# A change to a kernel

A Trainium2 kernel in Tile. Each change is traced through the code before it is run; then its result is given, and at the end why.

## The inputs

The reference program's inputs, by name, type and shape:

~~~text
x: float32 [8, 256, 256]
ctx_1024: float32 [8, 120, 256]
g_xattn: float32 [1]
g_ffn: float32 [1]
L0_xattn_w_q: float32 [256, 1024]
L0_xattn_w_kv: float32 [256, 2048]
L0_xattn_w_out: float32 [1024, 256]
L0_xattn_b_out: float32 [256]
L0_ffn_W1: float32 [8, 1024, 256]
L0_ffn_W2: float32 [8, 256, 1024]
L0_ffn_Wr: float32 [8, 256]
~~~

## The kernel

This version passes the check below. Lines that stand in the diff are not repeated here, as marked.

~~~python
from contextlib import ExitStack
import concourse.bass as bass
import concourse.tile as tile
from concourse import mybir
from concourse.bass import ds, ts
from concourse.masks import make_identity
from concourse._compat import with_exitstack
F32 = mybir.dt.float32
I32 = mybir.dt.int32
AF = mybir.ActivationFunctionType
ALU = mybir.AluOpType
AX = mybir.AxisListType
P = 128
B, N, D = 8, 256, 256
M = 120
HEADS, DH = 16, 64
INNER = HEADS * DH
E, DFF = 8, 1024
T = B * N
NBLK = T // P
GB = 4
GT = GB * P
NG = NBLK // GB
DC = D // P
IC = INNER // P
FC = DFF // P
# ... lines 27 to 35 stand in the diff
@with_exitstack
def tile_gated_xattn_moe(
    ctx: ExitStack,
    tc: tile.TileContext,
    x: bass.AP,
    ctxT: bass.AP,
    g_xattn: bass.AP,
    g_ffn: bass.AP,
    w_q: bass.AP,
    w_kv: bass.AP,
    w_out: bass.AP,
    b_out: bass.AP,
    w1T: bass.AP,
    w2T: bass.AP,
    wrT: bass.AP,
    out: bass.AP,
):
# ... lines 53 to 72 stand in the diff
    wkv_sb = part(6, 0, DC, 2 * INNER)
    wq_sb = part(7, 0, DC, INNER)
    wo_sb = part(7, DC * INNER, IC, D)
    ident = const.tile([P, P], F32, name="ident")
    make_identity(nc, ident)
    eps_t = const.tile([P, 1], F32, name="eps_t")
    nc.vector.memset(eps_t, LN_EPS)
    rank = const.tile([P, E], F32, name="rank")
    for e in range(E):
        nc.vector.memset(rank[:, e : e + 1], float(E - e))
    before = const.tile([P, P], F32, name="before")
    nc.gpsimd.memset(before, 1.0)
    nc.gpsimd.affine_select(
        before, before, [[1, P]], ALU.is_gt, 0.0, base=0, channel_multiplier=-1
    )
    ones = const.tile([P, P], F32, name="ones")
    nc.gpsimd.memset(ones, 1.0)
    tally = const.tile([P, NBLK + 1, E], F32, name="tally")
    nc.vector.memset(tally[:, 0, :], 0.0)
    first_row = const.tile([P, E], F32, name="first_row")
    for e in range(E):
        nc.vector.memset(first_row[:, e : e + 1], float(e * T))
    number = const.tile([P, NBLK], I32, name="number")
    nc.gpsimd.iota(number, [[P, NBLK]], base=0, channel_multiplier=1)
    empty = const.tile([P, XW], F32, name="empty")
    nc.vector.memset(empty, 0.0)
    nc.gpsimd.iota(empty[:, XID : XID + 1].bitcast(I32), [[0, 1]], base=T, channel_multiplier=1)
    wr_sb = const.tile([P, DC, E], F32, name="wr_sb")
    tg = const.tile([P, 2], F32, name="tg")
    bias_sb = const.tile([P, D], F32, name="bias_sb")
    def layer_norm(xb, rows, tag):
        st = small.tile([P, 2, nc.vector.BN_STATS_DIM], F32, tag="st", name=f"st_{tag}")
        mv = small.tile([P, 2, nc.vector.BN_AGGR_DIM], F32, tag="mv", name=f"mv_{tag}")
        for i in range(2):
# ... lines 107 to 114 stand in the diff
                ALU.subtract, ALU.mult,
            )
    def turned(dst, rows, tag):
        tr = ps_tr.tile([P, DC, 2, P], F32, tag="tr", name=f"lnT_{tag}")
        for i in range(2):
            for c in range(DC):
# ... lines 121 to 127 stand in the diff
            for c in range(DC):
                nc.tensor.matmul(
                    lg[:, i, :],
                    lhsT=xn2T[:, c, ts(i, P)],
                    rhs=wr_sb[:, c, :],
                    start=(c == 0),
                    stop=(c == DC - 1),
                )
        def t3(tag):
            return small.tile([P, GB, E], F32, tag=tag, name=f"{tag}_{g}")
        def t2(tag):
            return small.tile([P, GB], F32, tag=tag, name=f"{tag}_{g}")
        def wide(t):
            return t.unsqueeze(2).to_broadcast([P, GB, E])
        rank3 = rank.unsqueeze(1).to_broadcast([P, GB, E])
        def pick(p, which):
            m = t2(f"m{which}")
            nc.vector.tensor_reduce(m, p, AX.X, ALU.max)
            sc = t3(f"sc{which}")
            nc.vector.tensor_tensor(sc, p, wide(m), ALU.is_equal)
            nc.vector.tensor_tensor(sc, sc, rank3, ALU.mult)
            s = t2(f"s{which}")
            nc.vector.tensor_reduce(s, sc, AX.X, ALU.max)
            oh = t3(f"oh{which}")
            nc.vector.tensor_tensor(oh, sc, wide(s), ALU.is_equal)
            return m, oh
        lmax = t2("lmax")
        nc.vector.tensor_reduce(lmax, lg, AX.X, ALU.max)
        p = t3("p")
        nc.vector.tensor_tensor(p, lg, wide(lmax), ALU.subtract)
        nc.scalar.activation(p, p, AF.Exp)
        m1, oh1 = pick(p, 1)
        p2 = t3("p2")
        nc.vector.tensor_scalar(p2, oh1, -2.0, None, ALU.mult)
        nc.vector.tensor_tensor(p2, p2, p, ALU.add)
        m2, oh2 = pick(p2, 2)
        both = t3("both")
        nc.vector.tensor_tensor(both, oh1, oh2, ALU.add)
        for i in range(GB):
            n = g * GB + i
            nc.vector.tensor_tensor(
# ... lines 169 to 175 stand in the diff
        def t2(tag):
            return small.tile([P, GB], F32, tag=tag, name=f"{tag}_{g}")
        def wide(t):
            return t.unsqueeze(2).to_broadcast([P, GB, E])
        pp = ps_mm.tile([P, 512], F32, tag="mm", name=f"pp_{g}")
        nc.tensor.matmul(
            pp[:, : GB * E],
            lhsT=before,
            rhs=both.rearrange("p n e -> p (n e)"),
            start=True,
            stop=False,
        )
        nc.tensor.matmul(
            pp[:, : GB * E],
            lhsT=ones,
            rhs=tally[:, ts(g, GB), :].rearrange("p n e -> p (n e)"),
            start=False,
            stop=True,
        )
        den = t2("den")
        nc.vector.tensor_tensor(den, m1, m2, ALU.add)
        rden = t2("rden")
        nc.vector.reciprocal(rden, den)
        nc.vector.tensor_scalar(rden, rden, tg[:, 1:2], None, ALU.mult)
        nc.vector.tensor_tensor(both, both, p, ALU.mult)
        nc.vector.tensor_tensor(rows[:, :, D : D + E], both, wide(rden), ALU.mult)
        nc.vector.tensor_copy(
            rows[:, :, XID : XID + 1].bitcast(I32), number[:, ts(g, GB)].unsqueeze(2)
        )
        place = t3("place")
# ... lines 206 to 212 stand in the diff
            nc.vector.tensor_tensor(oh, oh, place, ALU.mult)
            slot = small.tile([P, GB], I32, tag=f"slot{which}", name=f"slot{which}_{g}")
            with nc.allow_low_precision("row numbers under 2**24, exact"):
                nc.vector.tensor_reduce(slot, oh, AX.X, ALU.add)
            for i in range(GB):
                send = nc.gpsimd.indirect_dma_start(
                    out=routed[:, :],
                    out_offset=bass.IndirectOffsetOnAxis(ap=slot[:, i : i + 1], axis=0),
                    in_=rows[:, i, :],
                    in_offset=None,
                )
                for other in sends:
# ... lines 225 to 496 stand in the diff
            allow_small_or_imprecise_dtypes=True,
        )
        nc.vector.tensor_scalar(at, at, upto[:, E - 1 : E], None, ALU.add)
        past = small.tile([P, FULLS, E], F32, tag="past", name="past", bufs=1)
        skipped = small.tile([P, FULLS, E], F32, tag="skipped", name="skipped", bufs=1)
        shape = [P, FULLS, E]
        nc.vector.tensor_tensor(
            past,
            upto.unsqueeze(1).to_broadcast(shape),
            at.unsqueeze(2).to_broadcast(shape),
            ALU.is_le,
        )
        nc.vector.tensor_tensor(
            skipped, past, full.unsqueeze(1).to_broadcast(shape), ALU.mult
        )
        expert = row("expert", FULLS)
        nc.vector.tensor_reduce(expert, past, AX.X, ALU.add)
        expert_i = row("expert_i", FULLS, I32)
        nc.vector.tensor_copy(expert_i, expert)
        before_it = row("before_it", FULLS)
        nc.vector.tensor_reduce(before_it, skipped, AX.X, ALU.add)
        nc.vector.tensor_tensor(before_it, at, before_it, ALU.subtract)
        nc.vector.tensor_scalar(before_it, before_it, float(P), None, ALU.mult)
        nc.vector.scalar_tensor_tensor(
            expert, expert, float(T), before_it, ALU.mult, ALU.add
# ... lines 522 to 643 stand in the diff
    import concourse.tile as _tile
    from concourse import mybir as _mybir
    from concourse.bass_utils import run_bass_kernel_spmd as _run
    a = {name: _np.asarray(v) for name, v in inputs.items()}
    laid_out = {
        "x": a["x"].reshape(T, D),
        "ctxT": a["ctx_1024"].reshape(B * M, D).transpose(1, 0),
        "g_xattn": a["g_xattn"],
        "g_ffn": a["g_ffn"],
        "w_q": a["L0_xattn_w_q"],
        "w_kv": a["L0_xattn_w_kv"],
        "w_out": a["L0_xattn_w_out"],
        "b_out": a["L0_xattn_b_out"],
        "w1T": a["L0_ffn_W1"].transpose(0, 2, 1),
        "w2T": a["L0_ffn_W2"].transpose(0, 2, 1),
        "wrT": a["L0_ffn_Wr"].transpose(1, 0),
    }
    nc = _bacc.Bacc("TRN2", target_bir_lowering=False, num_devices=1)
    arrays, args = {}, []
    for name, v in laid_out.items():
        v = _np.ascontiguousarray(v)
        arrays[f"in_{name}_dram"] = v
        args.append(
            nc.dram_tensor(
                f"in_{name}_dram", v.shape, _mybir.dt.from_np(v.dtype), kind="ExternalInput"
            ).ap()
        )
    args.append(
        nc.dram_tensor(
            "out_0_dram", (T, D), _mybir.dt.from_np(_np.dtype("float32")), kind="ExternalOutput"
        ).ap()
    )
    with _tile.TileContext(nc) as tc:
        tile_gated_xattn_moe(tc, *args)
    r = _run(nc, [arrays], core_ids=[0])
    return r.results[0]["out_0_dram"].reshape(B, N, D)
~~~

## The check

Each version is built for the chip and then run in the instruction-level simulator with its race detector on. The run must end, and the outputs must be finite and agree with the reference within bounds. A version can fail by a data race, a semaphore race, a deadlock, NaN or inf, wrong values, a read of memory that it has not written, or a refusal by the build. The simulator fills memory that was never written with NaN and refuses most reads of bytes that still belong to an earlier tile. Tile gives a tile its slot at its first write; tiles of one tag take their slots in the order in which the code first writes them, while other ready work may be reordered; a deadlock over slots is found when the kernel is built.

## Change 1, to the kernel above

~~~diff
--- before.py
+++ after.py
@@ -27,9 +27,9 @@
 XW = 272
 XID = D + E
 SLAB = 2 * D * DFF // P
-LASTS = E
-FULLS = 2 * NBLK - 1
-SURE = FULLS - (E - 1)
+FULLS = 29
+SURE = 16
+SPARE = 9
 NOWHERE = E * T
 LN_EPS = 1e-5
 QK_SCALE = DH**-0.5
@@ -53,20 +53,25 @@
     nc = tc.nc
     const = ctx.enter_context(tc.tile_pool(name="const", bufs=1))
     small = ctx.enter_context(tc.tile_pool(name="small", bufs=2))
-    ps_big = ctx.enter_context(
-        tc.tile_pool(name="ps_big", bufs=2, space=bass.MemoryType.PSUM)
-    )
+    late = ctx.enter_context(tc.tile_pool(name="late", bufs=1))
+    fp = ctx.enter_context(tc.tile_pool(name="ffn", bufs=2))
     ps_tr = ctx.enter_context(
         tc.tile_pool(name="ps_tr", bufs=2, space=bass.MemoryType.PSUM)
     )
-    ps_mm = ctx.enter_context(
-        tc.tile_pool(name="ps_mm", bufs=2, space=bass.MemoryType.PSUM)
+    attention = ExitStack()
+    ap = attention.enter_context(tc.tile_pool(name="attn", bufs=2))
+    ps_big = attention.enter_context(
+        tc.tile_pool(name="ps_big", bufs=1, space=bass.MemoryType.PSUM)
+    )
+    ps_mm = attention.enter_context(
+        tc.tile_pool(name="ps_mm", bufs=4, space=bass.MemoryType.PSUM)
     )
     routed = tc.dram_tile([E * T + P, XW], F32, name="routed")
     acc = tc.dram_tile([T + P, D], F32, name="acc")
     w_sb = const.tile([P, E, SLAB], F32, name="w_sb")
     def part(e, off, a, b):
         return w_sb[:, e, ds(off, a * b)].rearrange("p (a b) -> p a b", b=b)
+    oT_sb = [part(3, i * IC * N, IC, N) for i in range(2)]
     v_sb = [w_sb[:M, 4, ts(i, INNER)] for i in range(2)]
     pT_sb = part(4, 2 * INNER, 8, N)[:M]
     qT_sb = [part(5, i * IC * N, IC, N) for i in range(2)]
@@ -107,8 +112,8 @@
             nc.vector.bn_stats(st[:, i, :], xb[:, i, :])
             nc.vector.bn_aggr(mv[:, i, :], st[:, i, :])
         rstd = small.tile([P, 2], F32, tag="rstd", name=f"rstd_{tag}")
-        nc.scalar.activation(rstd, mv[:, :, 1], AF.Ln, bias=eps_t)
-        nc.scalar.activation(rstd, rstd, AF.Exp, scale=-0.5)
+        nc.scalar.activation(rstd, mv[:, :, 1], AF.Sqrt, bias=eps_t)
+        nc.vector.reciprocal(rstd, rstd)
         for i in range(2):
             nc.vector.tensor_scalar(
                 rows[i], xb[:, i, :], mv[:, i, 0:1], rstd[:, i : i + 1],
@@ -121,7 +126,8 @@
                 nc.tensor.transpose(tr[:, c, i, :], rows[i][:, ts(c, P)], ident)
         nc.vector.tensor_copy(dst, tr.rearrange("p c n t -> p c (n t)"))
     sends = []
-    def router(g, xn2T):
+    firsts = []
+    def router(g, xn2T, ps_mm):
         pl = ps_mm.tile([P, 512], F32, tag="mm", name=f"pl_{g}")
         lg = pl[:, : GB * E].rearrange("p (n e) -> p n e", e=E)
         for i in range(GB):
@@ -169,7 +175,21 @@
                 tally[:, n + 1, :], tally[:, n, :], both[:, i, :], ALU.add
             )
         return oh1, oh2, both, p, m1, m2
-    def places(g, rows, picked):
+    base = const.tile([P, E], F32, name="base")
+    def count(n, pool):
+        pc = pool.tile([P, 512], F32, tag="mm", name=f"pc_{n}")
+        nc.tensor.matmul(
+            pc[:, :E], lhsT=ones, rhs=tally[:, n, :], start=True, stop=True
+        )
+        return pc[:, :E]
+    bump = const.tile([P, E], F32, name="bump")
+    def fill_firsts():
+        nc.vector.tensor_scalar(
+            bump, count((NG - 1) * GB, ps_mm), -1.0, float(P), ALU.mult, ALU.add
+        )
+        nc.vector.tensor_scalar(bump, bump, 0.0, None, ALU.max)
+        nc.vector.tensor_tensor(base, bump, first_row, ALU.add)
+    def places(g, rows, picked, ps_mm):
         oh1, oh2, both, p, m1, m2 = picked
         def t3(tag):
             return small.tile([P, GB, E], F32, tag=tag, name=f"{tag}_{g}")
@@ -206,7 +226,7 @@
         nc.vector.tensor_tensor(
             place,
             pp[:, : GB * E].rearrange("p (n e) -> p n e", e=E),
-            first_row.unsqueeze(1).to_broadcast([P, GB, E]),
+            (first_row if g < NG - 1 else base).unsqueeze(1).to_broadcast([P, GB, E]),
             ALU.add,
         )
         for which, oh in enumerate((oh1, oh2)):
@@ -225,272 +245,282 @@
                     tc.declare_no_dep(
                         send.ins, other.ins, reason="each row of a list is sent once"
                     )
+                for first in firsts:
+                    tc.declare_no_dep(
+                        send.ins, first.ins, reason="rows behind those of the first tiles"
+                    )
                 sends.append(send)
-    with tc.tile_pool(name="attn", bufs=2) as ap:
-        ctxT_sb = ap.tile([P, DC, B * M], F32, name="ctxT_sb", bufs=1)
-        x_v = x.rearrange("(n p) d -> p n d", p=P)
-        acc_v = acc[:T, :].rearrange("(n p) d -> p n d", p=P)
-        ctx_v = ctxT.rearrange("(c p) t -> p c t", p=P)
-        wkv_v = w_kv.rearrange("(c p) f -> p c f", p=P)
-        wq_v = w_q.rearrange("(c p) f -> p c f", p=P)
-        HI = INNER // 2
-        def load_x(b):
-            xb = ap.tile([P, 2, D], F32, tag="x", name=f"x_{b}", bufs=4)
-            nc.sync.dma_start(xb, x_v[:, ts(b, 2), :])
-            return xb
-        def load_expert(e):
-            nc.sync.dma_start(
-                part(e, 0, DC, DFF), w1T[e].rearrange("(c p) f -> p c f", p=P)
-            )
-            nc.sync.dma_start(
-                part(e, DC * DFF, FC, D), w2T[e].rearrange("(c p) d -> p c d", p=P)
-            )
-        for i, src in enumerate((g_xattn, g_ffn)):
-            nc.gpsimd.dma_start(tg[:, i : i + 1], src.partition_broadcast(P))
-        nc.gpsimd.dma_start(bias_sb, b_out.partition_broadcast(P))
-        nc.gpsimd.dma_start(wr_sb, wrT.rearrange("(c p) e -> p c e", p=P))
-        xs = {}
-        nc.sync.dma_start(ctxT_sb[:, :, : 2 * M], ctx_v[:, :, : 2 * M])
-        xs[0] = load_x(0)
-        nc.scalar.dma_start(wkv_sb[:, :, :HI], wkv_v[:, :, :HI])
-        for h in range(2):
-            nc.sync.dma_start(wq_sb[:, :, ts(h, HI)], wq_v[:, :, ts(h, HI)])
-        for h in range(1, 4):
-            nc.scalar.dma_start(wkv_sb[:, :, ts(h, HI)], wkv_v[:, :, ts(h, HI)])
-        nc.sync.dma_start(ctxT_sb[:, :, 2 * M :], ctx_v[:, :, 2 * M :])
-        for b in range(1, 4):
-            xs[b] = load_x(b)
-        nc.sync.dma_start(wo_sb, w_out.rearrange("(c p) d -> p c d", p=P))
-        for e in range(E):
-            nc.sync.dma_start(
-                routed[ts(e, T), :].rearrange("(n p) w -> p n w", p=P),
-                empty.unsqueeze(1).to_broadcast([P, NBLK, XW]),
-            )
-        nc.sync.dma_start(routed[ds(NOWHERE, P), :], empty)
-        nc.sync.dma_start(acc[ds(T, P), :], empty[:, :D])
-        for e in range(4):
-            load_expert(e)
-        nc.scalar.activation(tg, tg, AF.Tanh)
-        nc.vector.tensor_scalar(bias_sb, bias_sb, tg[:, 0:1], None, ALU.mult)
-        def norm_x(b):
-            xn = [
-                ap.tile([P, D], F32, tag="xn", name=f"xn_{b}_{i}", bufs=2) for i in range(2)
-            ]
-            layer_norm(xs[b], xn, f"a{b}")
-            nc.gpsimd.tensor_tensor(
-                xs[b], xs[b], bias_sb.unsqueeze(1).to_broadcast([P, 2, D]), ALU.add
-            )
-            return xn
-        kTs = {}
-        def project_k(b, h):
-            if h == 0:
-                kTs[b] = ap.tile([P, IC, M], F32, tag="kT", name=f"kT_{b}")
-            pk = ps_mm.tile([P, 512], F32, tag="mm", name=f"pk_{b}_{h}")
-            for i in range(4):
-                for c in range(DC):
-                    nc.tensor.matmul(
-                        pk[:, ts(i, M)],
-                        lhsT=wkv_sb[:, c, ts(4 * h + i, P)],
-                        rhs=ctxT_sb[:, c, ts(b, M)],
-                        start=(c == 0),
-                        stop=(c == DC - 1),
-                    )
-            nc.vector.tensor_copy(
-                kTs[b][:, ts(h, 4), :].rearrange("p c m -> p (c m)"), pk[:, : 4 * M]
-            )
-        def project_q(b, xnT, h):
-            pq = ps_mm.tile([P, 2, N], F32, tag="mm", name=f"pq_{b}_{h}")
-            for i in range(2):
-                for c in range(DC):
-                    nc.tensor.matmul(
-                        pq[:, i, :],
-                        lhsT=wq_sb[:, c, ts(2 * h + i, P)],
-                        rhs=xnT[:, c, :],
-                        start=(c == 0),
-                        stop=(c == DC - 1),
-                    )
-            nc.scalar.copy(qT_sb[b % 2][:, ts(h, 2), :], pq)
-        def project_v(b, j):
-            pv = ps_mm.tile([P, 512], F32, tag="mm", name=f"pv_{b}_{j}")
+    ctxT_sb = ap.tile([P, DC, B * M], F32, name="ctxT_sb", bufs=1)
+    x_v = x.rearrange("(n p) d -> p n d", p=P)
+    acc_v = acc[:T, :].rearrange("(n p) d -> p n d", p=P)
+    ctx_v = ctxT.rearrange("(c p) t -> p c t", p=P)
+    wkv_v = w_kv.rearrange("(c p) f -> p c f", p=P)
+    wq_v = w_q.rearrange("(c p) f -> p c f", p=P)
+    HI = INNER // 2
+    def load_x(b):
+        xb = late.tile([P, 2, D], F32, tag="x", name=f"x_{b}", bufs=4)
+        nc.sync.dma_start(xb, x_v[:, ts(b, 2), :])
+        return xb
+    def load_expert(e):
+        nc.sync.dma_start(
+            part(e, 0, DC, DFF), w1T[e].rearrange("(c p) f -> p c f", p=P)
+        )
+        nc.sync.dma_start(
+            part(e, DC * DFF, FC, D), w2T[e].rearrange("(c p) d -> p c d", p=P)
+        )
+    for i, src in enumerate((g_xattn, g_ffn)):
+        nc.gpsimd.dma_start(tg[:, i : i + 1], src.partition_broadcast(P))
+    nc.gpsimd.dma_start(bias_sb, b_out.partition_broadcast(P))
+    nc.gpsimd.dma_start(wr_sb, wrT.rearrange("(c p) e -> p c e", p=P))
+    xs = {}
+    nc.sync.dma_start(ctxT_sb[:, :, : 2 * M], ctx_v[:, :, : 2 * M])
+    xs[0] = load_x(0)
+    nc.scalar.dma_start(wkv_sb[:, :, :HI], wkv_v[:, :, :HI])
+    for h in range(2):
+        nc.sync.dma_start(wq_sb[:, :, ts(h, HI)], wq_v[:, :, ts(h, HI)])
+    for h in range(1, 4):
+        nc.scalar.dma_start(wkv_sb[:, :, ts(h, HI)], wkv_v[:, :, ts(h, HI)])
+    nc.sync.dma_start(ctxT_sb[:, :, 2 * M :], ctx_v[:, :, 2 * M :])
+    for b in range(1, 4):
+        xs[b] = load_x(b)
+    nc.sync.dma_start(wo_sb, w_out.rearrange("(c p) d -> p c d", p=P))
+    for e in range(E):
+        nc.sync.dma_start(
+            routed[ts(e, T), :].rearrange("(n p) w -> p n w", p=P),
+            empty.unsqueeze(1).to_broadcast([P, NBLK, XW]),
+        )
+    nc.sync.dma_start(routed[ds(NOWHERE, P), :], empty)
+    nc.sync.dma_start(acc[ds(T, P), :], empty[:, :D])
+    for e in range(3):
+        load_expert(e)
+    nc.scalar.activation(tg, tg, AF.Tanh)
+    nc.vector.tensor_scalar(bias_sb, bias_sb, tg[:, 0:1], None, ALU.mult)
+    def norm_x(b):
+        xn = [
+            ap.tile([P, D], F32, tag="xn", name=f"xn_{b}_{i}", bufs=2) for i in range(2)
+        ]
+        layer_norm(xs[b], xn, f"a{b}")
+        nc.gpsimd.tensor_tensor(
+            xs[b], xs[b], bias_sb.unsqueeze(1).to_broadcast([P, 2, D]), ALU.add
+        )
+        return xn
+    kTs = {}
+    def project_k(b, h):
+        if h == 0:
+            kTs[b] = ap.tile([P, IC, M], F32, tag="kT", name=f"kT_{b}")
+        pk = ps_mm.tile([P, 512], F32, tag="mm", name=f"pk_{b}_{h}")
+        for i in range(4):
             for c in range(DC):
                 nc.tensor.matmul(
-                    pv[:M, :],
-                    lhsT=ctxT_sb[:, c, ts(b, M)],
-                    rhs=wkv_sb[:, c, ds(INNER + j * 512, 512)],
+                    pk[:, ts(i, M)],
+                    lhsT=wkv_sb[:, c, ts(4 * h + i, P)],
+                    rhs=ctxT_sb[:, c, ts(b, M)],
                     start=(c == 0),
                     stop=(c == DC - 1),
                 )
-            nc.scalar.copy(v_sb[b % 2][:, ts(j, 512)], pv[:M, :])
-        def scores(u):
-            b, o, nb = u
-            qT, kT = qT_sb[b % 2], kTs[b]
-            psc = ps_big.tile([P, 2, 512], F32, tag="big", name=f"psc_{b}_{o}_{nb}")
+        nc.vector.tensor_copy(
+            kTs[b][:, ts(h, 4), :].rearrange("p c m -> p (c m)"), pk[:, : 4 * M]
+        )
+    def project_q(b, xnT, h):
+        pq = ps_mm.tile([P, 2, N], F32, tag="mm", name=f"pq_{b}_{h}")
+        for i in range(2):
+            for c in range(DC):
+                nc.tensor.matmul(
+                    pq[:, i, :],
+                    lhsT=wq_sb[:, c, ts(2 * h + i, P)],
+                    rhs=xnT[:, c, :],
+                    start=(c == 0),
+                    stop=(c == DC - 1),
+                )
+        nc.scalar.copy(qT_sb[b % 2][:, ts(h, 2), :], pq)
+    def project_v(b, j):
+        pv = ps_mm.tile([P, 512], F32, tag="mm", name=f"pv_{b}_{j}")
+        for c in range(DC):
+            nc.tensor.matmul(
+                pv[:M, :],
+                lhsT=ctxT_sb[:, c, ts(b, M)],
+                rhs=wkv_sb[:, c, ds(INNER + j * 512, 512)],
+                start=(c == 0),
+                stop=(c == DC - 1),
+            )
+        nc.scalar.copy(v_sb[b % 2][:, ts(j, 512)], pv[:M, :])
+    def scores(u):
+        b, o, nb = u
+        qT, kT = qT_sb[b % 2], kTs[b]
+        psc = ps_big.tile([P, 2, 512], F32, tag="big", name=f"psc_{b}_{o}_{nb}")
+        for i in range(4):
+            for j in range(2):
+                nc.tensor.matmul(
+                    psc[:, j, ts(i, M)],
+                    lhsT=qT[ts(j, DH), 4 * o + i, ts(nb, P)],
+                    rhs=kT[ts(j, DH), 4 * o + i, :],
+                    start=True,
+                    stop=True,
+                )
+        mx = small.tile([P, 8], F32, tag="mx", name=f"mx_{b}_{o}_{nb}")
+        nc.vector.tensor_reduce(
+            mx.rearrange("p (j i) -> p j i", i=4),
+            psc[:, :, : 4 * M].rearrange("p j (i m) -> p j i m", m=M),
+            AX.X,
+            ALU.max,
+        )
+        nc.vector.tensor_scalar(mx, mx, -QK_SCALE, None, ALU.mult)
+        pr = ap.tile([P, 8, M], F32, tag="pr", name=f"pr_{b}_{o}_{nb}", bufs=3)
+        sm = small.tile([P, 8], F32, tag="sm", name=f"sm_{b}_{o}_{nb}")
+        for j in range(2):
             for i in range(4):
+                h = 4 * j + i
+                nc.scalar.activation(
+                    pr[:, h, :], psc[:, j, ts(i, M)], AF.Exp,
+                    bias=mx[:, h : h + 1], scale=QK_SCALE,
+                    accum_out=sm[:, h : h + 1],
+                )
+        nc.vector.reciprocal(sm, sm)
+        nc.vector.tensor_tensor(
+            pr, pr, sm.unsqueeze(2).to_broadcast([P, 8, M]), ALU.mult
+        )
+        return pr
+    def turn_pr(u, pr):
+        b, o, nb = u
+        for j in range(2):
+            tr = ps_tr.tile([P, 4, P], F32, tag="tr", name=f"tr_{b}_{o}_{nb}_{j}")
+            for i in range(4):
+                nc.tensor.transpose(tr[:M, i, :], pr[:, 4 * j + i, :], ident)
+            nc.scalar.copy(pT_sb[:, ts(j, 4), ts(nb, P)], tr[:M, :, :])
+    def weigh(b, o, ps_mm):
+        for h in range(2):
+            po = ps_mm.tile([P, 2, N], F32, tag="mm", name=f"po_{b}_{o}_{h}")
+            for k in range(2):
+                i = 2 * h + k
                 for j in range(2):
                     nc.tensor.matmul(
-                        psc[:, j, ts(i, M)],
-                        lhsT=qT[ts(j, DH), 4 * o + i, ts(nb, P)],
-                        rhs=kT[ts(j, DH), 4 * o + i, :],
+                        po[ts(j, DH), k, :],
+                        lhsT=v_sb[b % 2][:, ts(2 * (4 * o + i) + j, DH)],
+                        rhs=pT_sb[:, 4 * j + i, :],
                         start=True,
                         stop=True,
                     )
-            mx = small.tile([P, 8], F32, tag="mx", name=f"mx_{b}_{o}_{nb}")
-            nc.vector.tensor_reduce(
-                mx.rearrange("p (j i) -> p j i", i=4),
-                psc[:, :, : 4 * M].rearrange("p j (i m) -> p j i m", m=M),
-                AX.X,
-                ALU.max,
-            )
-            nc.vector.tensor_scalar(mx, mx, -QK_SCALE, None, ALU.mult)
-            pr = ap.tile([P, 8, M], F32, tag="pr", name=f"pr_{b}_{o}_{nb}", bufs=3)
-            sm = small.tile([P, 8], F32, tag="sm", name=f"sm_{b}_{o}_{nb}")
-            for j in range(2):
-                for i in range(4):
-                    h = 4 * j + i
-                    nc.scalar.activation(
-                        pr[:, h, :], psc[:, j, ts(i, M)], AF.Exp,
-                        bias=mx[:, h : h + 1], scale=QK_SCALE,
-                        accum_out=sm[:, h : h + 1],
-                    )
-            nc.vector.reciprocal(sm, sm)
-            nc.vector.tensor_tensor(
-                pr, pr, sm.unsqueeze(2).to_broadcast([P, 8, M]), ALU.mult
-            )
-            return pr
-        oTs = {}
-        def values(u, pr):
-            b, o, nb = u
-            for j in range(2):
-                tr = ps_tr.tile([P, 4, P], F32, tag="tr", name=f"tr_{b}_{o}_{nb}_{j}")
-                for i in range(4):
-                    nc.tensor.transpose(tr[:M, i, :], pr[:, 4 * j + i, :], ident)
-                nc.scalar.copy(pT_sb[:, ts(j, 4), ts(nb, P)], tr[:M, :, :])
-            if nb == 0:
-                return
-            if o == 0:
-                oTs[b] = ap.tile([P, IC, N], F32, tag="oT", name=f"oT_{b}", bufs=1)
-            for h in range(2):
-                po = ps_mm.tile([P, 2, N], F32, tag="mm", name=f"po_{b}_{o}_{h}")
-                for k in range(2):
-                    i = 2 * h + k
-                    for j in range(2):
-                        nc.tensor.matmul(
-                            po[ts(j, DH), k, :],
-                            lhsT=v_sb[b % 2][:, ts(2 * (4 * o + i) + j, DH)],
-                            rhs=pT_sb[:, 4 * j + i, :],
-                            start=True,
-                            stop=True,
-                        )
-                nc.vector.tensor_copy(oTs[b][:, ds(4 * o + 2 * h, 2), :], po)
-        groups = {}
-        def wide_out(b, k):
-            pw = ps_mm.tile([P, 512], F32, tag="mm", name=f"pw_{b}_{k}")
-            for ci in range(IC):
-                nc.tensor.matmul(
-                    pw[:, :D],
-                    lhsT=oTs[b][:, ci, ts(k, P)],
-                    rhs=wo_sb[:, ci, :],
-                    start=(ci == 0),
-                    stop=(ci == IC - 1),
-                )
-            nc.vector.scalar_tensor_tensor(
-                xs[b][:, k, :], pw[:, :D], tg[:, 0:1], xs[b][:, k, :], ALU.mult, ALU.add
-            )
-        def norm_y(b):
-            g, i = b // 2, b % 2
-            nc.sync.dma_start(acc_v[:, ts(b, 2), :], xs[b])
-            if i == 0:
-                rows = ap.tile([P, GB, XW], F32, tag="rows", name=f"rows_{g}", bufs=1)
-                nc.gpsimd.memset(rows[:, :, XID + 1 :], 0.0)
-                xn2T = ap.tile([P, DC, GT], F32, tag="xn2T", name=f"xn2T_{g}", bufs=1)
-                groups[g] = rows, xn2T
-            rows, _ = groups[g]
-            layer_norm(xs[b], [rows[:, 2 * i + k, :D] for k in range(2)], f"f{b}")
-        def turn_y(b):
-            g, i = b // 2, b % 2
-            rows, xn2T = groups[g]
-            turned(xn2T[:, :, ts(i, N)], [rows[:, 2 * i + k, :D] for k in range(2)], f"f{b}")
-        units = [(b, o, nb) for b in range(B) for o in range(2) for nb in range(2)]
-        picked = {}
-        with tc.manual_schedule(engines={mybir.EngineType.PE}):
-            xns = norm_x(0)
-            for h in range(2):
-                project_k(0, h)
-            xnT = ap.tile([P, DC, N], F32, tag="xnT", name="xnT_0")
-            turned(xnT, xns, "a0")
-            for h in range(4):
-                project_q(0, xnT, h)
-            prs = {0: scores(units[0])}
-            for j in range(2):
-                project_v(0, j)
-            xns = norm_x(1)
-            for s, (b, o, nb) in enumerate(units):
-                k = 2 * o + nb
-                if s + 1 < len(units):
-                    prs[s + 1] = scores(units[s + 1])
-                n = b + 1
-                if n < B:
-                    if k == 0:
-                        xnT = ap.tile([P, DC, N], F32, tag="xnT", name=f"xnT_{n}")
-                        turned(xnT, xns, f"a{n}")
-                        project_q(n, xnT, 0)
-                        project_k(n, 0)
-                    elif k == 1:
-                        project_q(n, xnT, 1)
-                    elif k == 2:
-                        project_q(n, xnT, 2)
-                        project_k(n, 1)
-                        project_v(n, 0)
-                    else:
-                        project_q(n, xnT, 3)
-                        project_v(n, 1)
-                if b > 0:
-                    if k < 2:
-                        wide_out(b - 1, k)
-                    if k == 1:
-                        norm_y(b - 1)
-                    if k == 3:
-                        turn_y(b - 1)
-                if k == 0 and b > 1 and b % 2 == 1:
-                    g = b // 2 - 1
-                    picked[g] = router(g, groups[g][1])
-                if k == 1 and b > 1 and b % 2 == 1:
-                    g = b // 2 - 1
-                    places(g, groups[g][0], picked[g])
-                if k == 2 and b + 2 < B:
-                    if b + 2 >= 4:
-                        xs[b + 2] = load_x(b + 2)
-                    xns = norm_x(b + 2)
-                values((b, o, nb), prs.pop(s))
-            for k in range(2):
-                wide_out(B - 1, k)
-            norm_y(B - 1)
-            turn_y(B - 1)
-            g = NG - 1
-            picked[g] = router(g, groups[g][1])
-            places(g, groups[g][0], picked[g])
-        for e in (6, 4, 5, 7):
-            load_expert(e)
-    with tc.tile_pool(name="ffn", bufs=2, reuse_waits="tile") as fp:
-        def row(tag, n, dtype=F32):
-            return small.tile([P, n], dtype, tag=tag, name=tag, bufs=1)
-        pc = ps_mm.tile([P, 512], F32, tag="mm", name="pc")
-        nc.tensor.matmul(
-            pc[:, :E], lhsT=ones, rhs=tally[:, NBLK, :], start=True, stop=True
-        )
+            nc.vector.tensor_copy(oT_sb[b % 2][:, ds(4 * o + 2 * h, 2), :], po)
+    groups = {}
+    def wide_out(b, k, ps_mm):
+        pw = ps_mm.tile([P, 512], F32, tag="mm", name=f"pw_{b}_{k}")
+        for ci in range(IC):
+            nc.tensor.matmul(
+                pw[:, :D],
+                lhsT=oT_sb[b % 2][:, ci, ts(k, P)],
+                rhs=wo_sb[:, ci, :],
+                start=(ci == 0),
+                stop=(ci == IC - 1),
+            )
+        nc.vector.scalar_tensor_tensor(
+            xs[b][:, k, :], pw[:, :D], tg[:, 0:1], xs[b][:, k, :], ALU.mult, ALU.add
+        )
+    def norm_y(b):
+        g, i = b // 2, b % 2
+        nc.sync.dma_start(acc_v[:, ts(b, 2), :], xs[b])
+        if i == 0:
+            rows = late.tile([P, GB, XW], F32, tag="rows", name=f"rows_{g}")
+            nc.gpsimd.memset(rows[:, :, XID + 1 :], 0.0)
+            xn2T = late.tile([P, DC, GT], F32, tag="xn2T", name=f"xn2T_{g}")
+            groups[g] = rows, xn2T
+        rows, _ = groups[g]
+        layer_norm(xs[b], [rows[:, 2 * i + k, :D] for k in range(2)], f"f{b}")
+    def turn_y(b):
+        g, i = b // 2, b % 2
+        rows, xn2T = groups[g]
+        turned(xn2T[:, :, ts(i, N)], [rows[:, 2 * i + k, :D] for k in range(2)], f"f{b}")
+    units = [(b, o, nb) for b in range(B) for o in range(2) for nb in range(2)]
+    picked = {}
+    manual = ctx.enter_context(tc.manual_schedule(engines={mybir.EngineType.PE}))
+    xns = norm_x(0)
+    for h in range(2):
+        project_k(0, h)
+    xnTs = {}
+    def turn_x(b):
+        xnTs[b] = ap.tile([P, DC, N], F32, tag="xnT", name=f"xnT_{b}")
+        turned(xnTs[b], xns, f"a{b}")
+    turn_x(0)
+    for h in range(2):
+        project_q(0, xnTs[0], h)
+    prs = {0: scores(units[0])}
+    for h in range(2, 4):
+        project_q(0, xnTs[0], h)
+    for j in range(2):
+        project_v(0, j)
+    xns = norm_x(1)
+    turn_x(1)
+    for s, (b, o, nb) in enumerate(units):
+        k = 2 * o + nb
+        n = b + 1
+        g = b // 2 - 1
+        routing = b > 1 and b % 2 == 1
+        if s + 1 < len(units):
+            prs[s + 1] = scores(units[s + 1])
+        if k == 0 and b > 0:
+            weigh(b - 1, 1, ps_mm)
+        if k == 2:
+            weigh(b, 0, ps_mm)
+        if k == 0 and routing:
+            picked[g] = router(g, groups[g][1], ps_mm)
+        if n < B:
+            project_q(n, xnTs[n], k)
+            if k == 0:
+                project_k(n, 0)
+            elif k == 1:
+                project_v(n, 0)
+            elif k == 3:
+                project_k(n, 1)
+                project_v(n, 1)
+        if k == 3 and n == B - 1:
+            load_expert(6)
+        if b > 0:
+            if k == 1 or k == 2:
+                wide_out(b - 1, k - 1, ps_mm)
+            if k == 2:
+                norm_y(b - 1)
+            if k == 3:
+                turn_y(b - 1)
+        if k == 1 and routing:
+            places(g, groups[g][0], picked[g], ps_mm)
+            if g == NG - 2:
+                fill_firsts()
+        if k == 2 and b + 2 < B:
+            if b + 2 >= 4:
+                xs[b + 2] = load_x(b + 2)
+            xns = norm_x(b + 2)
+        if k == 3 and b + 2 < B:
+            turn_x(b + 2)
+        turn_pr((b, o, nb), prs.pop(s))
+    attention.close()
+    fw = ctx.enter_context(tc.tile_pool(name="fw", bufs=2, reuse_waits="tile"))
+    ps_ph = ctx.enter_context(
+        tc.tile_pool(name="ps_ph", bufs=2, space=bass.MemoryType.PSUM, reuse_waits="tile")
+    )
+    ps_py = ctx.enter_context(
+        tc.tile_pool(name="ps_py", bufs=2, space=bass.MemoryType.PSUM, reuse_waits="tile")
+    )
+    def row(tag, n, dtype=F32):
+        return small.tile([P, n], dtype, tag=tag, name=tag, bufs=1)
+    def table():
         tiles_i = row("tiles_i", E, I32)
-        nc.vector.tensor_scalar(tiles_i, pc[:, :E], float(P - 1), None, ALU.add)
+        nc.vector.scalar_tensor_tensor(
+            tiles_i, count(NBLK, ps_py), -1.0, bump, ALU.add, ALU.add
+        )
         nc.vector.tensor_scalar(tiles_i, tiles_i, 7, None, ALU.arith_shift_right)
         full = row("full", E)
         nc.vector.tensor_scalar(full, tiles_i, -1.0, 0.0, ALU.add, ALU.max)
+        behind = row("behind", E)
+        nc.vector.tensor_scalar(behind, first_row, float(P), None, ALU.add)
         last_row = row("last_row", E, I32)
         nc.vector.scalar_tensor_tensor(
-            last_row, full, float(P), first_row, ALU.mult, ALU.add
+            last_row, full, float(P), behind, ALU.mult, ALU.add
         )
         upto = row("upto", E)
         one8 = row("one8", E)
         nc.vector.memset(one8, 1.0)
         nc.vector.tensor_tensor_scan(upto, one8, full, 0.0, ALU.mult, ALU.add)
+        total_i = row("total_i", 1, I32)
+        nc.vector.tensor_copy(total_i, upto[:, E - 1 : E])
         at = row("at", FULLS)
         nc.gpsimd.iota(
             at, [[1, FULLS]], base=-FULLS, channel_multiplier=0,
@@ -522,122 +552,163 @@
         )
         used = row("used", FULLS)
         nc.vector.tensor_scalar(used, at, 0.0, None, ALU.is_ge)
-        nc.vector.tensor_scalar(expert, expert, float(-NOWHERE), None, ALU.add)
+        nc.vector.tensor_scalar(expert, expert, float(P - NOWHERE), None, ALU.add)
         nc.vector.tensor_tensor(expert, expert, used, ALU.mult)
         full_row = row("full_row", FULLS, I32)
         nc.vector.tensor_scalar(full_row, expert, float(NOWHERE), None, ALU.add)
-        def load(i):
-            xt = fp.tile([P, XW], F32, tag="xt", name=f"xt_{i}", bufs=6)
-            if i < LASTS:
-                start = nc.sync.value_load(
-                    last_row[0:1, i : i + 1], min_val=0, max_val=NOWHERE - P
+        return last_row, expert_i, full_row, total_i
+    tables = []
+    def load(t):
+        kind, i = t
+        xt = fp.tile([P, XW], F32, tag="xt", name=f"xt_{kind}{i}", bufs=6)
+        if kind == "first":
+            firsts.append(nc.sync.dma_start(xt, routed[ds(i * T, P), :]))
+            return xt
+        last_row, _, full_row, _ = tables[0]
+        if kind == "last":
+            start = nc.sync.value_load(
+                last_row[0:1, i : i + 1], min_val=0, max_val=NOWHERE - P
+            )
+        else:
+            start = nc.sync.value_load(
+                full_row[0:1, i : i + 1], min_val=0, max_val=NOWHERE
+            )
+        nc.sync.dma_start(xt, routed[ds(start, P), :])
+        return xt
+    def weights(t, xt):
+        kind, i = t
+        if kind != "full":
+            return (
+                part(i, 0, DC, DFF),
+                part(i, DC * DFF, FC, D),
+                xt[:, D + i : D + i + 1],
+            )
+        expert_i = tables[0][1]
+        e = nc.vector.value_load(expert_i[0:1, i : i + 1], min_val=0, max_val=E - 1)
+        w1 = fw.tile([P, DC, DFF], F32, tag="w1", name=f"w1_{i}")
+        nc.vector.tensor_copy(
+            w1.rearrange("p c f -> p (c f)"),
+            w_sb[:, ds(e, 1), : DC * DFF].rearrange("p e f -> p (e f)"),
+        )
+        w2 = fw.tile([P, FC, D], F32, tag="w2", name=f"w2_{i}")
+        nc.vector.tensor_copy(
+            w2.rearrange("p c d -> p (c d)"),
+            w_sb[:, ds(e, 1), DC * DFF :].rearrange("p e f -> p (e f)"),
+        )
+        gate = fp.tile([P, 1], F32, tag="gate", name=f"gate_{i}", bufs=4)
+        nc.vector.tensor_copy(gate, xt[:, D : D + E][:, ds(e, 1)])
+        return w1, w2, gate
+    def turn(t, xt):
+        tr = ps_tr.tile([P, DC, P], F32, tag="tr", name=f"xtT_{t[0]}{t[1]}")
+        for c in range(DC):
+            nc.tensor.transpose(tr[:, c, :], xt[:, ts(c, P)], ident)
+        xT = fp.tile([P, DC, P], F32, tag="xT", name=f"xT_{t[0]}{t[1]}", bufs=3)
+        nc.vector.tensor_copy(xT, tr)
+        return xT
+    def up(t, xT, w1):
+        ph = ps_ph.tile([P, FC, P], F32, tag="ph", name=f"ph_{t[0]}{t[1]}")
+        for f in range(FC):
+            for c in range(DC):
+                nc.tensor.matmul(
+                    ph[:, f, :],
+                    lhsT=w1[:, c, ts(f, P)],
+                    rhs=xT[:, c, :],
+                    start=(c == 0),
+                    stop=(c == DC - 1),
                 )
-            else:
-                j = i - LASTS
-                start = nc.sync.value_load(
-                    full_row[0:1, j : j + 1], min_val=0, max_val=NOWHERE
-                )
-            nc.sync.dma_start(xt, routed[ds(start, P), :])
-            return xt
-        def weights(i, xt):
-            if i < LASTS:
-                return (
-                    part(i, 0, DC, DFF),
-                    part(i, DC * DFF, FC, D),
-                    xt[:, D + i : D + i + 1],
-                )
-            j = i - LASTS
-            e = nc.vector.value_load(expert_i[0:1, j : j + 1], min_val=0, max_val=E - 1)
-            w1 = fp.tile([P, DC, DFF], F32, tag="w1", name=f"w1_{i}")
-            nc.vector.tensor_copy(
-                w1.rearrange("p c f -> p (c f)"),
-                w_sb[:, ds(e, 1), : DC * DFF].rearrange("p e f -> p (e f)"),
-            )
-            w2 = fp.tile([P, FC, D], F32, tag="w2", name=f"w2_{i}")
-            nc.vector.tensor_copy(
-                w2.rearrange("p c d -> p (c d)"),
-                w_sb[:, ds(e, 1), DC * DFF :].rearrange("p e f -> p (e f)"),
-            )
-            gate = fp.tile([P, 1], F32, tag="gate", name=f"gate_{i}", bufs=4)
-            nc.vector.tensor_copy(gate, xt[:, D : D + E][:, ds(e, 1)])
-            return w1, w2, gate
-        def turn(i, xt):
-            tr = ps_tr.tile([P, DC, P], F32, tag="tr", name=f"xtT_{i}")
-            for c in range(DC):
-                nc.tensor.transpose(tr[:, c, :], xt[:, ts(c, P)], ident)
-            xT = fp.tile([P, DC, P], F32, tag="xT", name=f"xT_{i}", bufs=3)
-            nc.vector.tensor_copy(xT, tr)
-            return xT
-        def up(i, xT, w1):
-            ph = ps_big.tile([P, FC, P], F32, tag="big", name=f"ph_{i}")
-            for f in range(FC):
-                for c in range(DC):
-                    nc.tensor.matmul(
-                        ph[:, f, :],
-                        lhsT=w1[:, c, ts(f, P)],
-                        rhs=xT[:, c, :],
-                        start=(c == 0),
-                        stop=(c == DC - 1),
-                    )
-            hT = fp.tile([P, FC, P], F32, tag="hT", name=f"hT_{i}")
-            nc.scalar.activation(hT, ph, AF.Silu)
-            return hT
-        last_add = []
-        def down(i, hT, w2, gate, xt):
-            py = ps_mm.tile([P, 512], F32, tag="mm", name=f"py_{i}")
-            for f in range(FC):
-                nc.tensor.matmul(
-                    py[:, :D],
-                    lhsT=hT[:, f, :],
-                    rhs=w2[:, f, :],
-                    start=(f == 0),
-                    stop=(f == FC - 1),
-                )
-            y = fp.tile([P, D], F32, tag="y", name=f"y_{i}", bufs=3)
-            nc.vector.tensor_scalar(y, py[:, :D], gate, None, ALU.mult)
-            sure = i >= N_TILES - SURE
-            add = nc.gpsimd.indirect_dma_start(
-                out=out[:, :] if sure else acc[:, :],
-                out_offset=bass.IndirectOffsetOnAxis(
-                    ap=xt[:, XID : XID + 1].bitcast(I32), axis=0
+        hT = fp.tile([P, FC, P], F32, tag="hT", name=f"hT_{t[0]}{t[1]}")
+        nc.scalar.activation(hT, ph, AF.Silu)
+        return hT
+    last_add = []
+    def down(t, hT, w2, gate, xt):
+        py = ps_py.tile([P, 512], F32, tag="mm", name=f"py_{t[0]}{t[1]}")
+        for f in range(FC):
+            nc.tensor.matmul(
+                py[:, :D],
+                lhsT=hT[:, f, :],
+                rhs=w2[:, f, :],
+                start=(f == 0),
+                stop=(f == FC - 1),
+            )
+        y = fp.tile([P, D], F32, tag="y", name=f"y_{t[0]}{t[1]}", bufs=3)
+        nc.vector.tensor_scalar(y, py[:, :D], gate, None, ALU.mult)
+        sure = t[0] == "full" and t[1] >= FULLS - SURE
+        add = nc.gpsimd.indirect_dma_start(
+            out=out[:, :] if sure else acc[:, :],
+            out_offset=bass.IndirectOffsetOnAxis(
+                ap=xt[:, XID : XID + 1].bitcast(I32), axis=0
+            ),
+            in_=y,
+            in_offset=None,
+            compute_op=ALU.add,
+        )
+        if last_add:
+            tc.add_manual_dep(
+                add.ins,
+                last_add[-1].ins.name,
+                mybir.DependencyInfo(
+                    mybir.DependencyClass.Sync, mybir.DependencyReason.DATA
                 ),
-                in_=y,
-                in_offset=None,
-                compute_op=ALU.add,
-            )
-            if last_add:
-                tc.add_manual_dep(
-                    add.ins,
-                    last_add[-1].ins.name,
-                    mybir.DependencyInfo(
-                        mybir.DependencyClass.Sync, mybir.DependencyReason.DATA
-                    ),
-                    reason="sums of one token",
-                )
-            last_add.append(add)
-            if i == N_TILES - SURE - 1:
-                move = nc.sync.dma_start(out, acc[:T, :])
-                last_add.append(move)
-        N_TILES = LASTS + FULLS
-        AHEAD = 4
-        xts = {i: load(i) for i in range(AHEAD)}
-        ready, pending = {}, None
-        with tc.manual_schedule(engines={mybir.EngineType.PE}):
-            for i in range(N_TILES):
-                if i == 0:
-                    ready[0] = (turn(0, xts[0]), weights(0, xts[0]))
-                if i + AHEAD < N_TILES:
-                    xts[i + AHEAD] = load(i + AHEAD)
-                xT, (w1, w2, gate) = ready.pop(i)
-                if i + 1 < N_TILES:
-                    nxt = xts[i + 1]
-                    w = weights(i + 1, nxt)
-                    ready[i + 1] = (turn(i + 1, nxt), w)
-                hT = up(i, xT, w1)
-                if pending is not None:
-                    down(*pending)
-                pending = (i, hT, w2, gate, xts.pop(i))
-            down(*pending)
+                reason="sums of one token",
+            )
+        last_add.append(add)
+        if t == ("full", FULLS - SURE - 1):
+            move = nc.sync.dma_start(out, acc[:T, :])
+            last_add.append(move)
+    state = {"ready": None, "pending": None}
+    def open_tile(t, xt):
+        state["ready"] = (t, xt, weights(t, xt), turn(t, xt))
+    def close_tile():
+        if state["pending"] is not None:
+            down(*state["pending"])
+            state["pending"] = None
+    def go_up():
+        t, xt, (w1, w2, gate), xT = state["ready"]
+        hT = up(t, xT, w1)
+        return t, hT, w2, gate, xt
+    order = [("first", e) for e in (0, 1, 2, 6, 3, 4, 5, 7)]
+    order += [("last", e) for e in range(E)]
+    order += [("full", j) for j in range(SPARE, FULLS)]
+    AHEAD = 4
+    xts = {i: load(order[i]) for i in range(AHEAD)}
+    load_expert(5)
+    open_tile(order[0], xts[0])
+    g = NG - 1
+    for i, t in enumerate(order):
+        if i == 16:
+            total_i = tables[0][3]
+            total = nc.values_load(total_i[0:1, 0:1], min_val=0, max_val=FULLS)
+            with tc.If(total > FULLS - SPARE):
+                for j in range(SPARE):
+                    tj = ("full", j)
+                    xt = load(tj)
+                    w1, w2, gate = weights(tj, xt)
+                    hT = up(tj, turn(tj, xt), w1)
+                    down(tj, hT, w2, gate, xt)
+        new = go_up()
+        if i + AHEAD < len(order):
+            if i + AHEAD == 8:
+                tables.append(table())
+            xts[i + AHEAD] = load(order[i + AHEAD])
+        if i + 1 < len(order):
+            open_tile(order[i + 1], xts[i + 1])
+        if i == 0:
+            weigh(B - 1, 1, ps_py)
+            load_expert(4)
+        close_tile()
+        state["pending"] = new
+        if i == 1:
+            for k in range(2):
+                wide_out(B - 1, k, ps_py)
+            norm_y(B - 1)
+            load_expert(3)
+            load_expert(7)
+        if i == 2:
+            turn_y(B - 1)
+            picked[g] = router(g, groups[g][1], ps_py)
+        if i == 3:
+            places(g, groups[g][0], picked[g], ps_py)
+    close_tile()
 def kernel(**inputs):
     import numpy as _np
     import concourse.bacc as _bacc
~~~

### Trace

1. Hunks in order.
 - Constants: FULLS 31 to 29, SURE 24 to 16, new SPARE 9, LASTS removed.
 - Pools: `late`, `ffn` and `ps_tr` are outer; `attn`, `ps_big` (bufs 1) and `ps_mm` (bufs 4) sit on `attention`; `oT_sb` moves into slab 3.
 - Norm: Ln/Exp becomes Sqrt plus reciprocal.
 - Router/places: PSUM pool passed in; new `base`, `bump`, `count`, `fill_firsts`; the last group uses `base`.
 - Sends: no dependency against `firsts`.
 - Attention: `weigh` delayed, q/k/v and turn order changed, `load_expert(6)` inside the loop.
 - FFN: `fw`, `ps_ph`, `ps_py`; order first/last/full; last batch folded into the first trips; `tc.If` for nine spare tiles.

2. PSUM. Attention: `ps_tr` 2 banks, `ps_big` 1 x 4 KiB = 2, `ps_mm` 4; 8 in all. After `attention.close()`: 2 + `ps_ph` 2 x 2 + `ps_py` 2 = 8. The Trainium skill's PSUM page gives 8 banks, so both fit exactly. The new pools carry `reuse_waits="tile"`.

3. SBUF, bytes per partition, 32-byte padding.
 - const: w_sb 131072, the rest 4512 (`tally` 544, `empty` 1088, `bias_sb` 1024, three 512-byte matrices, small ones); 135584.
 - small: eight t3 tags 2048, seven t2 tags 448, slots 128, st/mv/rstd 256, mx/sm 128, `past`+`skipped` 1856, row tags 992; 5856.
 - late: 8192 + 4352 + 4096 = 16640.
 - ffn: 6528 + 128 + 3072 + 8192 + 3072 = 20992.
 - attn: 7680 + 2048 + 7680 + 4096 + 11520 = 33024; fw is 32768 in the same place.
 Sum 212096. The skill's SBUF page gives about 208 KiB, 212992. It fits with about 700 bytes left, barring hidden helper allocations.

4. Slab aliasing. Slab 3 holds oT (2 x 2048 floats), 4 v and pT, 5 qT, 6 wkv, 7 wq and wo. Early loads are now `range(3)`, so 3 is left alone. `load_expert(6)` comes at b=6, k=3, after `project_k(7,1)` and `project_v(7,1)`, the last wkv reads. `load_expert(5)` follows all scores; 4 follows `weigh(B - 1, 1, ps_py)`; 3 and 7 follow the last `wide_out`. First uses: 6 at i=3, 3 at i=4, 4 at i=5, 5 at i=6, 7 at i=7. Every load is written before its use.

5. Attention order. Does `scores` at k=3 for (b+1,0,0) have its q and k? It needs chunks 0..3: q halves h=0,1 from k=0,1, and `project_k(n, 0)` from k=0. Chunks 4..7 are needed first at k=1 of b+1; q h=2,3 and `project_k(n, 1)` come by k=3 of b. At the start, `scores(units[0])` follows q h=0,1.
 `weigh(b, 0)` at k=2 reads pT from k=0,1 before `turn_pr` of k=2 overwrites it; `weigh(b-1, 1)` at k=0 likewise. `project_v(n, 0)` at k=1 overwrites v_sb[(b-1)%2] only after that weigh. `wide_out(b-1)` at k=1,2 reads oT[(b-1)%2], complete after k=0.

6. Slots. xnT[b+2] at k=3 takes the slot of xnT[b], last read one batch earlier. xn: `turn_x(b+1)` precedes `norm_x(b+2)`. kT[n] replaces kT[n-2], last read at k=2 of the batch before. xs[4] at b=2 replaces xs[0], finished by `norm_y(0)` at b=1, k=2. rows_1 is first written at b=3, k=2, after `places(0)` at k=1; xn2T_1 after router(0). `ps_big` with one buffer: psc for s+1 waits only for the max and Exp reads of unit s, which wait on no later PE work. No cycle.

7. First tiles. At b=7, k=1 `fill_firsts` counts tally[12], written by router(2). bump = max(128 - c, 0), base = first_row + bump. Can a send of group 3 touch rows 0..127 of a list? If c is 30, bump is 98 and the first new row is 128; if c is 200, it is 200. No. All eight `firsts` are loaded by i=3, before `places(3)`, and program order puts them behind the sends of groups 0..2. The declared absence of dependency is true for the actual rows. Rows c..127 keep `empty`: gate zero, index T+p, which exists in `acc`.

8. Does writing acc for batch 7 clash with the first add? `down(order[0])` at i=1 precedes `norm_y(B - 1)`. First tiles hold tokens below 1536 or T+p; batch 7 begins at 1792. No sum is overwritten, and both accesses go to the tracked `acc`.

9. Table. L = count + bump is at least 128. tiles_i = (L-1)>>7, tiles behind the first. full = max(tiles_i - 1, 0); last_row = first_row + 128 + 128*full. At most full = 14: 7T + 128 + 1792 = NOWHERE - 128, within `max_val`. The scalar_tensor_tensor has one PSUM input, which is legal. tally[16] is written by router(3) at i=2; `table()` runs at i=4.

10. Is FULLS enough? Two experts with 2048 each give 14 + 14 = 28. With bump: early 1536 each in A and B, last group spread with 510 in C, gives 31 - 2 = 29. In general the sum of floors is at most 31 and at least two experts are unbumped, so 29 bounds it.
 Are sixteen tiles sure? The sum of full is at least 4096/128 - 16 = 16. Tiles j >= 13 are therefore used and full (rows from 128 to L are contiguous), so no index T+p reaches `out`. Unused tiles read NOWHERE and add to acc. The move follows j=12.

11. Spare branch. at = j - 29 + total; if total <= 20, j < 9 is unused, so skipping is right. At i=16, xt live: indices 15..19, one slot of six free. hT: index 15 holds one of two. w1/w2: order[16] holds one of two. xT: one of three. Each spare tile ends with its `down`, so its slots come back, given that slots come from a free pool rather than by rotation. The page on Tile's scheduler has a free pool; no cycle is shown.
 `add_manual_dep` ties the add after the branch to an add inside it. Ordinary tracking of `acc` needs the same order; how the builder counts a skipped branch cannot be seen here.

12. PE order in the tail. go_up(4) needs expert 3, loaded at i=1; the count matmul for the table comes after it, and the sync loads at i=4 need that table. The chain runs one way. xt for i+4 takes the slot of i-2, whose `down` ran at trip i-1. Sqrt plus reciprocal gives the same rstd within the check's likely bounds; the skill measures sqrt at 58 ULP over [1,2).

13. No failing step was found. The riskiest new access is the read of `routed[ds(i * T, P), :]` undeclared against the last group's sends; `(first_row if g < NG - 1 else base)` closes it. Residual doubt: the roughly 700 bytes of space and the conditional block with its slots and waits. The forecast is a pass.

Verdict before the run: it passes the check (chance of passing: 66 in 100).

### Result

The version deadlocked.

~~~text
DeadlockException: Deadlock detected!
Tile xt_full0_3607 (needed by I-3606, BassTileConditionalBlock from kernel.py::681) is waiting for a slot of tag 'xt' of pool 'ffn' (bufs=6); only 5 of that tag's slots are held (by xt_full10_3449, xt_full11_3498, xt_full12_3547, xt_full9_3400, xt_last7_3351), but this control-flow block can't start until as many are free as its body uses.
If the tiles on a line above must be live at the same time, raise bufs= for their tag or give some of them another tag.
  line 747, in kernel: with _tile.TileContext(nc) as tc:
~~~

## Trying a fix

The message says that the conditional block, which starts with `xt_full0`, cannot start: five of the six `xt` slots are held, and the block wants as many free as its body uses. At `i == 16` the held tiles are `last7` (pending), `full9` (ready) and `full10` to `full12` (loaded ahead). All five are released only by `down` calls behind the block, so one slot is free. The change's `with tc.If` encloses `for j in range(SPARE)`, hence nine `xt` tiles; step 11 assumed that one slot would serve them in turn. The same shape asks too much of `hT`, `xT`, `w1` and `w2`. Each block has to ask for no more than one slot of a tag. One `tc.If` per spare tile supplies that; more buffers would exceed the space left.

~~~diff
--- before.py
+++ after.py
@@ -679,6 +679,6 @@
             total_i = tables[0][3]
             total = nc.values_load(total_i[0:1, 0:1], min_val=0, max_val=FULLS)
-            with tc.If(total > FULLS - SPARE):
-                for j in range(SPARE):
+            for j in range(SPARE):
+                with tc.If(total > FULLS - SPARE):
                     tj = ("full", j)
                     xt = load(tj)
~~~

Each block now holds one tile per tag: `xt` has one of six free, `hT`, `w1` and `w2` one of two, `xT` two of three, and the PSUM tags are drained. Its `down` lies inside it, so the next block finds the slots free. No space is added. Nine branches instead of one, and the manual dependencies between adds in different blocks, are the new risk; a race or space fault hidden so far is another. Chance of passing: 66 in 100.

The patched version passed the check.

The run confirms that one `tc.If` per spare tile lets the build finish and pass; it was not run on a chip, and whether the builder counted nine tiles or a smaller peak stays open; the message shows only that the body wanted more than the one free `xt` slot. The bound of one slot per tag set before the run was stricter than the rule: it fits `xt`, `hT`, `w1` and `w2`, which had one free each, while `xT` had two. The patch cures the fault for the check and keeps the order, tile counts and the skip. It gives up overlap between spare tiles and puts nine runtime branches where one stood.

## Why change 1 failed

The deciding rule comes from the message: a control-flow block starts only when, for each tag, as many slots are free as its body uses. Slots held by tiles whose last readers must stay behind the block, as here by the PE order of `tc.manual_schedule` and the chain of adds, cannot come free first, so the block waits for its own successors and the build stops. The kernel before the change had no conditional there: its tiles were unrolled, and each `down` freed a slot before a later load needed it.

On a chip. The build stops while the instructions are being ordered, so no program exists and nothing reaches a chip.

The trace in hindsight. Step 11 went wrong: "so its slots come back, given that slots come from a free pool rather than by rotation." Its count of five held and one free was right. It then counted on the one free slot to serve the trips in turn, as in an unrolled Python loop, but the conditional is scheduled as one discrete unit that can't start until as many slots are free as its body uses. The printed code gave the test: `for j in range(SPARE)` creates nine tiles of a tag with `bufs=6`, and nine each of `w1` and `w2` with two slots, one already held.

Step 13 ranked the undeclared `routed` read as riskiest and left the conditional as residual doubt. The `add_manual_dep` across the block, left open in step 11, is unchanged in the patched version, where it also links adds in neighbouring blocks.

To carry over. When a change puts a loop that allocates tiles inside a Tile conditional, compare per tag the slots its body may use with the slots left free by tiles whose readers come after the block. The number of tiles the body creates, up to `bufs`, is a safe bound for the first figure; the builder may ask for fewer, but do not count on slots being returned between the body's own trips.
